# A change to a kernel

A Trainium2 kernel in raw Bass. Each change is traced through the code before it is run; then its result is given, and at the end why.

## The inputs

From the reference program:

~~~python
kernel_name = 'mk_gnn_ffn_d2_gnn_r8_4d6b20'
~~~

The reference program's inputs, by name, type and shape:

~~~text
x: float32 [1250, 512]
src: int32 [21250]
dst: int32 [21250]
L0_gnn_W: float32 [512, 512]
L0_gnn_b: float32 [512]
L0_gnn_gamma: float32 [512]
L0_gnn_beta: float32 [512]
L0_ffn_Wq: float32 [512, 1024]
L0_ffn_bq: float32 [1024]
L0_ffn_keys: float32 [8, 2, 256, 64]
L0_ffn_w_down: float32 [65536, 512]
L0_ffn_w_up: float32 [65536, 512]
L1_gnn_W: float32 [512, 512]
L1_gnn_b: float32 [512]
L1_ffn_W: float32 [8, 512, 512]
~~~

## The kernel

This version passes the check below. Parts that the changes do not touch are left out, as marked.

~~~python
from contextlib import ExitStack
import numpy as np
import concourse.bass as bass
from concourse import mybir
F32 = mybir.dt.float32
F16 = mybir.dt.float16
I32 = mybir.dt.int32
I16 = mybir.dt.int16
U32 = mybir.dt.uint32
ALU = mybir.AluOpType
ACT = mybir.ActivationFunctionType
AX = mybir.AxisListType
P = 128
N = 1250
D = 512
E = 21250
NT = -(-N // P)
NPAD = NT * P
LAST = N - (NT - 1) * P
FT = D // P
H = 8
NK = 256
HK = H * 8
# ... lines 24 to 34 left out
CODES = NT * WIN
# ... lines 36 to 43 left out
HALVES = {9 + i: (i // 2, i % 2) for i in range(2 * EARLY)}
PART_AFTER = {w: p for w, (p, half) in HALVES.items() if half}
TILES_OF = [2, 4, 6, 8, NT]
ORDER = ["x0", "x1", "x2", "w0", "x3", "w1", "x4", "x5", "hist", "x6", "degs", "w2", "x7", "w3", "x8", "w4", "x9", "w5"]
# ... lines 48 to 52 left out
GS = 2
SHARES = 2
NG = HK // GS
RING = 10
SPARE = P - LAST
HELD = -(-LAST // SPARE)
WIDTH = -(-HK // (HELD + 1))
OWN = HELD * WIDTH
GUESTS = HK - OWN
NG_LAST = OWN // GS
GROUPS = (NT - 1) * NG + NG_LAST
DB = 4
# ... lines 65 to 77 left out
NU = NT
class Places:
    def __init__(self, y_stats, y_inv, y_norm, y_copy, y_keep, queries, q_lag, scores, s_lag, m_lag, sums):
        self.y_stats, self.y_root, self.y_inv, self.y_norm, self.y_flip = y_stats, y_stats, y_inv, y_norm, y_norm
        self.y_copy, self.y_keep = y_copy, y_keep
        self.queries, self.q_copy = queries, [q + q_lag for q in queries]
        self.scores = scores
        self.s_copy = [s + s_lag for s in scores]
        self.maxes = [s + s_lag + m_lag for s in scores]
# ... lines 87 to 119 stand in the diff
BEGUN = {(NT - 1) * NG + 23 + u_: u_ for u_ in range(3)}
for q_ in range(3):
    WIDEN[(NT - 1) * NG + (15, 19, 21)[q_]] = 3 * PAIRED + q_
LAST_WIDE = 3 * (PAIRED + 1)
def widened(k, q, s, n):
    if q == LAST_WIDE - 1:
# ... lines 126 to 131 stand in the diff
    pass
def lay_out(nc, ctx, k):
    def sb(name, cols, dt=F32, rows=P):
        return ctx.enter_context(nc.sbuf_tensor(name, [rows, cols], dt))
# ... lines 136 to 143 left out
    k.yT = k.front[:, 8704:9216]
    k.qT = k.front[:, 9216:9728]
    k.gt = k.front[:, 9728:10240]
# ... lines 147 to 153 stand in the diff
    k.xT = k.big[:, 5120:10240]
    k.stage = k.big[:, 10240:11520]
    k.w0 = k.big[:, 12800:14848]
# ... lines 157 to 168 left out
    def spare(at, n, rows=P):
        return k.big[0:rows, 11520 + at:11520 + at + n]
# ... lines 171 to 188 left out
    hots = k.back[:, :].bitcast(F16)
# ... lines 190 to 194 left out
    k.hosts = k.wq[:, P:(1 + HELD) * P].rearrange("p (h c) -> p h c", c=P)
    k.both = k.wq[:, (1 + HELD) * P:(1 + 2 * HELD) * P].rearrange("p (h c) -> p h c", c=P)
    k.routes = k.wq[:, (1 + 2 * HELD) * P:(1 + 3 * HELD) * P]
# ... lines 198 to 200 left out
    k.w1 = [k.w1_all[:, f * D:(f + 1) * D] for f in range(FT)]
    k.share = k.AT[:, 10496 + FT * D:10496 + FT * D + P]
# ... lines 203 to 205 left out
    k.ones1 = k.y[:, P:2 * P]
    k.xb = [k.x[:, r * NPAD:r * NPAD + ROW] for r in range(XR)]
    k.ob = [k.outT[:, r * D:(r + 1) * D] for r in range(XR)]
# ... lines 209 to 214 stand in the diff
    k.qcol = sb("qcol", 2, rows=NS)
    k.qcoli = sb("qcoli", 1, I32, rows=NS)
    k.iota8 = sb("iota8", 8)
# ... lines 218 to 221 left out
    k.mm = sb("mm", 2, rows=NS)
    k.lh = sb("lh", 4, rows=NW)
# ... lines 224 to 242 left out
    k.yco = sb("yco", 4)
# ... lines 244 to 252 left out
    k.sc = [k.sca[:, :], k.pick[:, H * 64:2 * H * 64]]
# ... lines 254 to 288 left out
    k.at = piece(832, SLOTS)
    k.ati = piece(852, SLOTS).bitcast(I32)
    def ps(name, cols, dt=F32):
        return ctx.enter_context(nc.psum_tensor(name, [P, cols], dt))
# ... lines 293 to 301 stand in the diff
    k.S = k.acc[1][:, 0:1024].rearrange("p (c n) -> p c n", c=2)
    k.slot = [k.big[:, s * 1024:(s + 1) * 1024] for s in range(16)]
# ... lines 304 to 314 stand in the diff
    k.S1 = [banks[0][:, 0:NK], banks[5][:, 0:NK]]
def program(nc, x_d, xt_d, src_d, dst_d, w0t_d, par_d, wq_d, keys_d, wdu_d, w1_d, b1_d, we_d, out_d):
    k = Net()
    with ExitStack() as ctx:
        k.nc = nc
        lay_out(nc, ctx, k)
        def sem(name):
            return ctx.enter_context(nc.semaphore(name))
# ... lines 323 to 383 left out
        k.w1_centred = sem("w1_centred")
# ... lines 385 to 396 left out
        k.y_hosted = sem("y_hosted")
# ... lines 398 to 404 left out
        k.g_used = sem("g_used")
        k.tk_ready = sem("tk_ready")
        k.x1_done = sem("x1_done")
# ... lines 408 to 417 left out
        k.topk_done = sem("topk_done")
        k.idx_ready = sem("idx_ready")
        k.exp_in = sem("exp_in")
        k.exp_done = sem("exp_done")
        k.prob_ready = sem("prob_ready")
# ... lines 423 to 428 stand in the diff
        k.var4_ready = sem("var4_ready")
        k.sd4_ready = sem("sd4_ready")
# ... lines 431 to 450 left out
        k.landed = [ctx.enter_context(nc.semaphore(f"landed{r}")) for r in range(RING)]
# ... lines 452 to 470 left out
def sync_program(sp, k):
    sp.wait_ge(k.edges_pre, 1)
    full, even = (NS - 1) * SPAN, EVEN * SPAN
    for c, d in enumerate((k.dst_d, k.src_d)):
        cols = slice(c * SPAN, (c + 1) * SPAN)
        sp.dma_start(k.ei[0:EVEN, cols], d[0:even].rearrange("(q n) -> q n", n=SPAN)).then_inc(k.edges_in, 16)
    for c, d in enumerate((k.dst_d, k.src_d)):
        cols = slice(c * SPAN, (c + 1) * SPAN)
# ... lines 479 to 484 left out
    for c, (c0, n) in enumerate(CHUNKS):
# ... lines 486 to 506 left out
    sp.wait_ge(k.grp_done, GROUPS + RING)
    sp.wait_ge(k.x2_done, NT)
# ... lines 509 to 517 left out
    for r, at in enumerate(firsts):
# ... lines 519 to 535 left out
def pool_program(pool, k):
# ... lines 537 to 540 left out
    pool.memset(k.ident[:, :], 0.0)
# ... lines 542 to 550 left out
    pool.affine_select(out=k.ident[:, :], in_=k.ident[:, :], compare_op=ALU.not_equal, fill=1.0, base=0,
                       pattern=[[-1, P]], channel_multiplier=1)
    pool.affine_select(out=k.move, in_=k.move, compare_op=ALU.is_ge, fill=0.0, base=12 * WIN,
                       pattern=[[-4, 7 * WIN]], channel_multiplier=1)
# ... lines 555 to 560 stand in the diff
    pool.drain().then_inc(k.consts, 1)
    pool.memset(k.x[:, (NT - 1) * D:NT * D], 0.0).then_inc(k.xpad, 1)
    pool.memset(k.key[:, 2 * NS:KEYS], NOWHERE)
# ... lines 564 to 570 left out
    for t in range(NT):
        pool.tensor_scalar(k.dg[:, t * P:(t + 1) * P], k.ident[:, :], k.dri[:, t:t + 1], None, ALU.mult)
# ... lines 573 to 575 left out
    for t in range(NT):
        pool.wait_ge(k.at_done, (t + 1) * (P // WIN))
        pool.tensor_tensor(loops(t), loops(t), k.ident[:, :], ALU.add).then_inc(k.loops_done, 1)
    pool.wait_ge(k.sums_done, 1)
    for t in range(NT):
# ... lines 581 to 584 left out
        pool.tensor_tensor(loops(t), loops(t), k.ident[:, :], ALU.subtract)
# ... lines 586 to 589 left out
    pool.memset(k.share, 1.0 / D)
    pool.drain().then_inc(k.few_done, 1)
    for i in range(NT):
        if i == 0:
            pool.wait_ge(k.cleared, 16 * CLEARS)
        for g in range(groups_of(i)):
            if g == 0:
                pool.wait_ge(k.idx_ready, i + SHARES if i else 1)
            if i == 0 and g and g % (NG // SHARES) == 0:
                pool.wait_ge(k.idx_ready, g // (NG // SHARES) + 1)
            n = i * NG + g
            r = n % RING
            pool.wait_ge(k.grp_done, n + 1)
            for s in range(GS):
                j = g * GS + s
                pool.indirect_dma_start(
                    out=k.slot[r * GS + s], out_offset=None, in_=k.wdu_d,
# ... lines 607 to 623 left out
    pool.wait_ge(k.x2_done, NT)
# ... lines 625 to 640 left out
    for n, (a, b) in enumerate(BATCHES):
# ... lines 642 to 672 left out
    word, at, most = words[w % BATCH // 2], w % 2 * 2 * BITS, (1 << BITS) - 1
# ... lines 674 to 676 left out
def count_bank(k, w):
    return (k.banks[0], k.banks[1], k.tr[0], k.tr[1])[w % 4] if w >= FOUR_BANKS else k.banks[w % 2]
def column(eng, k, value, most):
    return k.nc.s_assert_within(eng.snap(value), 0, most,
                                skip_runtime_bounds_check_because="low <= row < NS, the looped row at most FIXED after it")
def XW_BANK(k, t):
    return k.banks[(3, 4, 5, 2)[t % 4]]
def act_program(act, k):
    copy = ACT.Copy
    act.wait_ge(k.iota_made, 1)
    act.activation(k.iota, k.iotai, copy)
    act.activation(k.iotaX, k.iotai[:, 0:P].unsqueeze(2).to_broadcast([P, P, BLOCK]), copy).then_inc(k.iota_ready, 1)
    def codes_of(table, bank):
        return act.activation(table[:, 0:2 * NS].rearrange("p (q b) -> p b q", b=2),
                              bank[:, 0:2 * NS].rearrange("p (b q) -> p b q", b=2), copy).then_inc(k.edgeT_done, 1)
    act.wait_ge(k.edgeT_ready, 1)
    codes_of(k.src16, k.banks[4])
    codes_of(k.lo16, k.tr[1])
    act.wait_ge(k.edgeT_ready, 2)
    codes_of(k.hi16, k.tr[0])
    codes_of(k.key, k.banks[5])
    act.wait_ge(k.wsum_psum, 1)
    act.activation(k.wmean, k.banks[2], copy, scale=1.0 / D).then_inc(k.wmean_ready, 1)
    def keep_counts(w):
        at = k.AT[:, :].rearrange("p (j c) -> p j c", c=NPAD)
        act.wait_ge(k.acc_ready, w + 1)
        act.activation(at[:, :, w * WIN:(w + 1) * WIN], count_bank(k, w)[:, 0:CODES].rearrange("p (j c) -> p j c", c=WIN),
                       copy).then_inc(k.at_done, 1)
    def xw(t):
        return k.xw[:, t * D:(t + 1) * D]
    def keep_xw(t):
        act.wait_ge(k.xw_psum, t + 1)
        if t < LATE:
            act.activation(xw(t), XW_BANK(k, t), copy).then_inc(k.xw_kept, 1)
        else:
            act.activation(xw(t), XW_BANK(k, t), copy, scale=k.comb[:, t:t + 1]).then_inc(k.xw_ready, 1)
    def scale_early():
        act.wait_ge(k.coef_ready, 1)
        act.drain()
        for t in range(LATE):
            act.activation(xw(t), xw(t), copy, scale=k.comb[:, t:t + 1]).then_inc(k.xw_ready, 1)
    def roots():
# ... lines 719 to 721 left out
        act.activation(k.rs[:, 0:NT], k.mv[:, NT:2 * NT], ACT.Sqrt, bias=k.eps[:, :]).then_inc(k.sd0_ready, 1)
    def spread(n):
        act.wait_ge(k.dinvB_psum, n)
        if n == 1:
            act.activation(k.dinvB[:, 0:512], k.tr[0][:, :], copy)
            act.activation(k.dinvB[:, 512:1024], k.tr[1][:, :], copy).then_inc(k.dinvB_ready, 1)
        else:
            act.activation(k.dinvB[:, 1024:NPAD], k.tr[0][:, 0:NPAD - 1024], copy).then_inc(k.dinvB_ready, 1)
# ... lines 730 to 746 left out
    def row_roots(o):
        act.wait_ge(k.bnvar_ready, o + 2)
        act.activation(k.bsd[:, o:o + 2], k.bmv[:, FT + o:FT + o + 2], ACT.Sqrt, bias=k.eps[:, :]).then_inc(k.bnsd_ready, 1)
        table_of(ACT.Gelu, o + 1)
        act.wait_ge(k.bn_ready, o // 2 + 1)
    def gelu(o, i0, i1):
        piece = k.outT[:, o * NPAD + i0 * P:o * NPAD + i1 * P]
        act.activation(piece, piece, ACT.Gelu, bias=k.bsc[:, FT + o:FT + o + 1],
# ... lines 755 to 765 left out
    def y_root(i):
        act.wait_ge(k.yvar_ready, i + 1)
        act.activation(k.tsd[:, 0:1], k.tmv[:, 2:3], ACT.Sqrt, bias=k.eps[:, :]).then_inc(k.ysd_ready, 1)
    def x_root(i):
        act.wait_ge(k.xvar_ready, i + 1)
        act.activation(k.tsd[:, 1:2], k.tmv[:, 3:4], ACT.Sqrt, bias=k.eps[:, :]).then_inc(k.xsd_ready, 1)
    def copy_yT(i):
        act.wait_ge(k.yt_ready, i + 1)
        act.activation(k.yT[:, :], k.YT, copy).then_inc(k.yT_done, 1)
    def y_norm(i):
        act.wait_ge(k.yco_ready, i + 1)
# ... lines 777 to 789 stand in the diff
        guests = k.ident[:, 0:HELD * SPARE].rearrange("p (h c) -> p h c", c=SPARE)
        act.wait_ge(k.q_ready, 4 * NT)
        act.activation(k.takes[:, 0:LAST], own, copy)
        act.activation(k.takes[:, LAST:P], k.ident[:, LAST:P], copy, scale=0.0)
        act.activation(k.hosts[:, :, 0:LAST], own.unsqueeze(1).to_broadcast([P, HELD, LAST]), copy, scale=0.0)
        act.activation(k.hosts[:, :, LAST:P], guests, copy)
        act.activation(k.both[:, :, 0:LAST], own.unsqueeze(1).to_broadcast([P, HELD, LAST]), copy)
        act.activation(k.both[:, :, LAST:P], guests, copy).then_inc(k.tables_ready, 1)
    def keep_routes():
        act.wait_ge(k.routes_psum, 1)
        act.activation(k.routes, k.RT, copy).then_inc(k.routes_ready, 1)
    def copy_q(i, c):
# ... lines 802 to 804 left out
        for h in (2 * c, 2 * c + 1):
            act.activation(k.qT[:, (h % 4) * P:(h % 4 + 1) * P], k.Q[:, (h % 4) * P:(h % 4 + 1) * P], ACT.Identity,
                           bias=k.par[:, 4 * FT + h:4 * FT + h + 1]).then_inc(k.qT_done, 1)
    def copy_scores(i, h):
        act.wait_ge(k.s_ready, i * H + h + 1)
        if i * H + h >= 2:
            act.wait_ge(k.topk_done, i * H + h - 1)
        act.activation(k.sc[h % 2].rearrange("p (c n) -> p c n", c=2), k.S[:, :, 0:NK], copy).then_inc(k.sc_ready, 1)
    def widen(q):
# ... lines 814 to 816 left out
        if q >= 2:
            act.wait_ge(k.g_ready, units_through(q - 2) if q < LAST_WIDE - 1 else PAIRED * NU)
        for s, j in enumerate(UNIT_TILES[q // 3]):
            ins = act.activation(widened(k, q, s, n), k.few[:, j * NPAD + c0:j * NPAD + c0 + n], copy)
        ins.then_inc(k.wide_ready, 1)
    def scale_sums(t):
        act.wait_ge(k.g_used, (PAIRED - 1) * NU + t + 1)
        piece = k.agg1[:, t * D:(t + 1) * D]
        act.activation(piece, piece, copy, scale=k.dri[:, NT + t:NT + t + 1]).then_inc(k.sums_scaled, 1)
    def copy_xf(i):
        act.wait_ge(k.x2_flipped, i + 1)
        if i >= 3:
            act.wait_ge(k.g_ready, ((i - 3) // 2 + 1) * NU)
        act.activation(k.g[i % 3], k.TK[i % 2], copy).then_inc(k.xf_ready, 1)
    def keep_g(i):
        act.wait_ge(k.g_psum, i + 1)
        act.wait_ge(k.hco_ready, i + 1)
        act.activation(k.g[i % 3], k.TK[i % 2], copy, scale=k.hco[:, 0:1]).then_inc(k.g_kept, 1)
# ... lines 835 to 837 left out
    def search_step(i, at, g):
        if g == at.y_root:
            y_root(i)
        if g == at.y_norm:
# ... lines 842 to 857 stand in the diff
                copy_xf(i - 1)
            if i and g == AfterTile(i).keep:
# ... lines 860 to 862 left out
            n = i * NG + g
# ... lines 864 to 868 left out
                tables()
            if i == NT - 2 and g == ROUTED:
# ... lines 871 to 883 stand in the diff
        act.wait_ge(k.s_ready, h + 1)
        if h >= 4:
            act.wait_ge(k.topk_done, h - 3)
        act.activation(k.sc[h // 2 % 2].rearrange("p (c n) -> p c n", c=2), k.S[:, :, 0:NK], copy).then_inc(k.sc_ready, 1)
# ... lines 888 to 896 left out
    keep_y(0)
# ... lines 898 to 907 left out
    for a, b in BATCHES:
        act.wait_ge(k.var4_ready, b)
        act.activation(k.rs[:, a:b], k.mv[:, NT + a:NT + b], ACT.Sqrt, bias=k.eps[:, :]).then_inc(k.sd4_ready, 1)
    def norm_z(m, r, use):
        act.wait_ge(k.zn_ready, m)
        act.wait_ge(k.loaded[r], use * 16 + 16)
        act.activation(k.zn[r % 2], k.xb[r][:, 0:D], ACT.Identity, bias=k.xb[r][:, D + 1:D + 2],
                       scale=k.xb[r][:, D:D + 1]).then_inc(k.zn_ready, 1)
    def copy_zT(m, par):
        act.wait_ge(k.zt_ready, m + 1)
        act.activation(k.zT[par][:, :], k.ZB[par], copy).then_inc(k.zT_done, 1)
# ... lines 919 to 928 left out
def dve_program(dve, k):
    def stats(tile, t):
# ... lines 931 to 945 left out
    dve.tensor_tensor(ed, ed, md, ALU.subtract)
    dve.tensor_tensor(es, es, ms, ALU.subtract)
# ... lines 948 to 961 left out
    dve.tensor_reduce(k.mask, k.ident[:, :].rearrange("p (s c) -> p c s", c=4), AX.X, ALU.add)
    def one_hots(out, codes, n, block):
        cols = slice(block * BLOCK, (block + 1) * BLOCK)
        return dve.tensor_tensor(out[:, 0:n, cols], codes[:, cols].unsqueeze(1).to_broadcast([P, n, BLOCK]),
                                 k.iotaX[:, 0:n, :], ALU.is_equal)
    def histogram_hots():
        dve.wait_ge(k.edgeT_done, 4)
        for block in range(4):
            cols = slice(block * BLOCK, (block + 1) * BLOCK)
# ... lines 971 to 976 left out
    def centered(f):
        dve.wait_ge(k.wmean_ready, 1)
        rows = k.w0[:, f * D:(f + 1) * D]
        dve.tensor_tensor(rows, rows, k.wmean, ALU.subtract).then_inc(k.wc_dve, 1)
# ... lines 981 to 1016 left out
    def marks(w, first, words, later):
# ... lines 1018 to 1021 left out
        for row in range(FIXED):
# ... lines 1023 to 1027 left out
        if (w + 2) % BATCH == 0 and w + 2 < NW:
            later = words_of(dve, k, w + 2)
        with dve.Fori(first, end) as row:
            col = column(dve, k, (row + shift) * 2, 2 * (NS - 1))
            half = dve.snap((row & 1) * (2 * CODES))
            dve.wait_ge(k.looped_used, row + 1)
# ... lines 1034 to 1039 left out
    def scaled_part(p):
# ... lines 1041 to 1044 left out
        dve.tensor_tensor(k.outT[:, o * NPAD + c0:o * NPAD + c0 + n], k.banks[2 + p % 4][:, 0:n], k.dinvB[:, c0:c0 + n],
# ... lines 1046 to 1051 left out
    def residual(t):
        tile = k.x[:, t * D:(t + 1) * D]
        dve.tensor_scalar(tile, tile, k.pq[:, t:t + 1], k.pq[:, NT + t:NT + t + 1], ALU.mult, ALU.subtract)
# ... lines 1055 to 1058 left out
    at = marks(0, 0, words, None)
    at = marks(1, *at)
    histogram_hots()
    at = marks(2, *at)
    dve.wait_ge(k.x_in, 48)
    for t in range(NT // 2):
        stats(k.x[:, t * D:(t + 1) * D], t)
    dve.wait_ge(k.hist_psum, 1)
    prod = k.prod.rearrange("p (h c) -> p h c", c=4)
    dve.tensor_tensor(prod, k.tr[0][:, 0:4 * NW].rearrange("p (h c) -> p h c", c=4),
# ... lines 1069 to 1072 left out
    for t in range(NT // 2, NT):
        stats(k.x[:, t * D:(t + 1) * D], t)
    dve.wait_ge(k.indeg_psum, 1)
    dve.tensor_scalar(k.deg[:, 0:NT], k.tr[1][:, 0:NT], 1.0, None, ALU.add)
    dve.tensor_scalar(k.deg[:, NT:2 * NT], k.tr[1][:, 0:NT], 1.0, None, ALU.max)
# ... lines 1078 to 1081 left out
    at = marks(3, *at)
# ... lines 1083 to 1091 left out
    for w in range(4, 9 + 2 * EARLY + 5):
# ... lines 1093 to 1096 left out
        for n, (c0, cols, w0) in enumerate(DEGREES[:-1]):
# ... lines 1098 to 1111 left out
    def row_scales(o):
        rows, shifts = slice(o, o + 2), slice(FT + o, FT + o + 2)
        bias, gamma, beta = (k.par[:, c * FT + o:c * FT + o + 2] for c in range(3))
        dve.drain()
        dve.tensor_tensor(k.bnm[:, rows], k.bmv[:, rows], bias, ALU.add)
        dve.drain()
        dve.tensor_tensor(k.bnm[:, rows], bias, k.bnm[:, rows], ALU.subtract)
        dve.wait_ge(k.bnsd_ready, o // 2 + 1)
        dve.reciprocal(k.bsd[:, rows], k.bsd[:, rows])
        dve.drain()
        dve.tensor_tensor(k.bsc[:, rows], k.bsd[:, rows], gamma, ALU.mult)
        dve.drain()
        dve.tensor_tensor(k.bsc[:, shifts], k.bnm[:, rows], k.bsc[:, rows], ALU.mult)
# ... lines 1125 to 1139 left out
        row_stats(o)
        row_stats(o + 1)
        row_scales(o)
# ... lines 1143 to 1149 stand in the diff
    def y_stats(i):
        dve.bn_stats(k.tst[:, 0:6], k.x[:, i * D:(i + 1) * D])
        dve.drain()
        dve.bn_aggr(k.tmv[:, 0:4:2], k.tst[:, 0:6]).then_inc(k.yvar_ready, 1)
    def y_inv(i):
        dve.wait_ge(k.ysd_ready, i + 1)
        inv = k.yco[:, i % 2 * 2:i % 2 * 2 + 1]
        dve.reciprocal(inv, k.tsd[:, 0:1])
        dve.drain()
        dve.scalar_tensor_tensor(k.yco[:, i % 2 * 2 + 1:i % 2 * 2 + 2], k.tmv[:, 0:1], -1.0, inv, ALU.mult,
# ... lines 1160 to 1167 stand in the diff
        dve.drain()
        dve.bn_aggr(k.tmv[:, 1:4:2], k.tst[:, 6:12]).then_inc(k.xvar_ready, 1)
    def x_inv(i):
        dve.wait_ge(k.xsd_ready, i + 1)
        dve.reciprocal(k.tsd[:, 3:4], k.tsd[:, 1:2])
        dve.drain()
        dve.tensor_tensor(k.hco[:, 0:1], k.tsd[:, 3:4], k.dri[:, i + 2 * NT:i + 2 * NT + 1], ALU.mult).then_inc(k.hco_ready, 1)
# ... lines 1175 to 1184 stand in the diff
        else:
            dve.tensor_tensor(piece, piece, bank, ALU.add).then_inc(k.g_used, 1)
    def maxes(i, h):
# ... lines 1188 to 1190 left out
    def finds(i, h):
# ... lines 1192 to 1195 left out
        ins.then_inc(k.topk_done, 1)
# ... lines 1197 to 1211 left out
    def codes():
        dve.drain()
        best = k.best[:, :].rearrange("p (h a) -> p h a", a=8)
        dve.tensor_tensor(k.sm[:, :].rearrange("p (h a) -> p h a", a=8), best,
                          best[:, :, 0:1].to_broadcast([P, H, 8]), ALU.subtract).then_inc(k.exp_in, 1)
# ... lines 1217 to 1225 left out
    def rows():
# ... lines 1227 to 1259 left out
    def search_step(i, at, g):
# ... lines 1261 to 1278 left out
        if g == at.rows:
            rows()
# ... lines 1281 to 1284 left out
    def tile(i):
        for g in range(groups_of(i)):
# ... lines 1287 to 1292 stand in the diff
                x_inv(i - 1)
            if n in UNIT_ADD:
                add_unit(UNIT_ADD[n])
            if n - 2 in LATER:
                add_gelu(LATER[n - 2])
# ... lines 1298 to 1301 left out
            r = n % RING
# ... lines 1303 to 1306 left out
            if g == 0:
                if i < NT - 1:
# ... lines 1309 to 1320 stand in the diff
    def first_pair(h):
        dve.wait_ge(k.sc_ready, h // 2 + 1)
# ... lines 1323 to 1329 left out
        ins.then_inc(k.topk_done, 1)
# ... lines 1331 to 1338 left out
        ins.then_inc(k.topk_done, 1)
    def first_part(b):
        hh = H // SHARES
        at, n = b * hh * 8, hh * 8
        heads = slice(at, at + n)
# ... lines 1344 to 1359 left out
        places = slice(2 * at, 2 * (at + n))
# ... lines 1361 to 1363 left out
        dve.tensor_copy(k.posf[:, places], k.posab[:, places])
        dve.drain()
        marked = k.pickh[:, 8 * 2 * at:8 * 2 * (at + n)]
        dve.tensor_tensor(marked.rearrange("p (j a) -> p j a", a=8),
                          k.posf[:, places].unsqueeze(2).to_broadcast([P, 2 * n, 8]),
# ... lines 1369 to 1374 left out
        dve.tensor_reduce(k.iab[:, places], marked.rearrange("p (j a) -> p j a", a=8), AX.X, ALU.add)
# ... lines 1376 to 1387 left out
    dve.tensor_tensor(k.sm[:, :].rearrange("p (h a) -> p h a", a=8), sums_of,
                      sums_of[:, :, 0:1].to_broadcast([P, H, 8]), ALU.subtract).then_inc(k.exp_in, 1)
# ... lines 1390 to 1393 left out
    dve.drain()
    for g in range(FIRST.y_stats, 0):
# ... lines 1396 to 1402 stand in the diff
    def row_scales(n):
        a, b = BATCHES[n]
        dve.wait_ge(k.sd4_ready, n + 1)
        inv = k.zxv[:, a:b, D:D + 1]
        mean = k.mv[:, a:b].unsqueeze(2)
        dve.reciprocal(inv, k.rs[:, a:b].unsqueeze(2))
        dve.tensor_tensor(k.z0[:, a:b].unsqueeze(2), k.zxv[:, a:b, 0:1], mean, ALU.subtract)
        dve.drain()
        dve.tensor_tensor(k.z0[:, a:b].unsqueeze(2), k.z0[:, a:b].unsqueeze(2), inv, ALU.mult)
        dve.scalar_tensor_tensor(k.zxv[:, a:b, D + 1:D + 2], mean, -1.0, inv, ALU.mult, ALU.mult)
# ... lines 1413 to 1442 left out
    for t in range(NT):
# ... lines 1444 to 1449 left out
        dve.scalar_tensor_tensor(k.zx[t][:, 0:D], k.F[t % 6], k.dri[:, NT + t:NT + t + 1],
                                 k.x[:, t * D:(t + 1) * D], ALU.mult, ALU.add).then_inc(k.x3_done, 1)
        dve.drain()
        stats(k.zx[t][:, 0:D], t)
# ... lines 1454 to 1460 left out
        for n, (a, b) in enumerate(BATCHES[:-1]):
# ... lines 1462 to 1493 left out
    dve.scalar_tensor_tensor(k.ati, k.at, -float(NT), k.begins, ALU.add, ALU.subtract)
# ... lines 1495 to 1529 left out
def pe_program(pe, k):
    ident = k.ident[:, :]
# ... lines 1532 to 1539 left out
    flip_codes(k.tr[1], k.emf[:, 0:SPAN]).then_inc(k.edgeT_ready, 1)
    pe.wait_ge(k.codes_ready, 2)
    flip_codes(k.tr[0], k.code[:, SPAN:2 * SPAN])
    flip_codes(k.banks[5], k.code[:, 0:SPAN]).then_inc(k.edgeT_ready, 1)
    for c in range(2):
        ins = pe.transpose(k.acc[0][0:NW, c * NS:(c + 1) * NS], k.ov[:, (2 + c) * NW:(3 + c) * NW],
                           k.ident[0:NS, 0:NS])
    ins.then_inc(k.lowT_ready, 1)
    pe.wait_ge(k.w_in, 16)
    for f in range(FT):
        ins = pe.matmul(k.banks[2], k.ones, k.w0[:, f * D:(f + 1) * D], start=(f == 0), stop=(f == FT - 1))
        if f == 1:
            pe.wait_ge(k.bounds_ready, 1)
            pe.matmul(k.banks[1][0:1, 0:NW], k.lh[:, 0:1], k.ident[0:NW, 0:NW], start=True, stop=True).then_inc(k.row_ready, 1)
# ... lines 1554 to 1586 left out
    def window(w, first, words, later):
# ... lines 1588 to 1598 left out
        if (w + 2) % BATCH == 0 and w + 2 < NW:
            later = words_of(pe, k, w + 2)
        with pe.Fori(first, end) as row:
            col = column(pe, k, (row + shift) * 2, 2 * (NS - 1))
            half = pe.snap((row & 1) * (2 * CODES))
            pe.wait_ge(k.looped_ready, row + 1)
# ... lines 1605 to 1611 left out
        return end, later if (w + 1) % BATCH == 0 else words, later
    def spread_roots(tiles):
        for t in tiles:
            ins = pe.matmul(k.tr[t // 4 % 2][:, (t % 4) * P:(t % 4 + 1) * P], k.ones, k.dg[:, t * P:(t + 1) * P],
                            start=True, stop=True)
        ins.then_inc(k.dinvB_psum, 1)
    def part(p, tiles):
# ... lines 1619 to 1626 left out
        for t in tiles:
            ins = pe.matmul(k.banks[2 + p % 4][:, 0:n], k.xw[:, t * D + o * P:t * D + (o + 1) * P],
# ... lines 1629 to 1635 left out
    at = 0, words_of(pe, k, 0), None
    for name in ORDER:
        if name[0] == "x":
            weighted(int(name[1:]))
        elif name[0] == "w":
# ... lines 1641 to 1643 left out
        elif name == "hist":
# ... lines 1645 to 1647 left out
    for w in range(6, NW):
        at = window(w, *at)
# ... lines 1650 to 1655 left out
        if w in HALVES:
            p, half = HALVES[w]
            part(p, range(half * NT // 2, (half + 1) * NT // 2))
    for w in range(NW, 9 + 2 * EARLY):
        p, half = HALVES[w]
        part(p, range(half * NT // 2, (half + 1) * NT // 2))
    for p in range(EARLY, len(PARTS)):
        part(p, range(NT))
    def flip_gelu(i, bank, rows):
        for o in rows:
            ins = pe.transpose(bank[:, o * P:(o + 1) * P], k.outT[:, o * NPAD + i * P:o * NPAD + (i + 1) * P], ident)
        return ins
    def unread(bank, rows, times):
        for _ in range(times):
            pe.matmul(bank, ident, rows, start=True, stop=True)
# ... lines 1671 to 1674 left out
    for i in range(4):
        flip_gelu(i, k.early[i], range(2))
    unread(k.YT, k.wq[:, 0:D], 1)
    for i in range(4):
        pe.wait_ge(k.gelu_done, 5 if i else 4)
        flip_gelu(i, k.early[i], range(2, FT)).then_inc(k.tk_ready, 1)
    def flip_y(i):
        pe.wait_ge(k.y_ready, i + 1)
        for f in range(FT):
            ins = pe.transpose(k.YT[:, f * P:(f + 1) * P], k.y[:, f * P:(f + 1) * P], ident)
# ... lines 1685 to 1695 left out
    def scores(i, h):
# ... lines 1697 to 1699 left out
        for c in range(2):
            half = slice(64 * c, 64 * c + 64)
            ins = pe.matmul(k.S[:, c, 0:NK], k.qT[half, (h % 4) * P:(h % 4 + 1) * P],
                            k.keys[half, h * NK:(h + 1) * NK], start=True, stop=True)
        ins.then_inc(k.s_ready, 1)
    def w1_means():
# ... lines 1706 to 1712 stand in the diff
        for f in range(FT):
            ins = pe.transpose(k.TK[i % 2][:, f * P:(f + 1) * P], k.x[:, i * D + f * P:i * D + (f + 1) * P], ident)
        ins.then_inc(k.x2_flipped, 1)
    def times_w1(i, f):
        if f == 0:
            pe.wait_ge(k.xf_ready, i + 1)
            if i == 0:
                pe.wait_ge(k.w1_centred, FT)
        ins = pe.matmul(k.TK[i % 2], k.g[i % 3][:, f * P:(f + 1) * P], k.w1[f], start=(f == 0), stop=(f == FT - 1))
        if f == FT - 1:
            ins.then_inc(k.g_psum, 1)
    def add_up(bank, j, t, begin, end):
# ... lines 1725 to 1727 left out
        return pe.matmul(bank, counts[:, t % 4 * P:(t % 4 + 1) * P], k.g[j % 3], start=begin, stop=end)
    def unit(n):
        pe.wait_ge(k.g_kept, UNIT_TILES[n // NU][-1] + 1)
# ... lines 1731 to 1740 stand in the diff
        pe.wait_ge(k.g_used, PAIRED * NU)
        pe.wait_ge(k.g_kept, NT - 1)
        if t >= 6:
            pe.wait_ge(k.x3_done, t - 5)
        add_up(k.F[t % 6], NT - 2, t, True, False)
    def route():
        pe.wait_ge(k.tables_ready, 1)
        pe.wait_ge(k.qT_done, NT * H)
        for h in range(HELD):
# ... lines 1750 to 1757 stand in the diff
    def host_rows():
        rows = k.iab[:, 0:HK]
        pe.wait_ge(k.rows_known, 1)
        pe.wait_ge(k.routes_ready, 1)
        pe.matmul(k.gather_psum, k.takes, rows[:, 0:OWN], start=True, stop=False)
        for h in range(HELD):
            ins = pe.matmul(k.gather_psum[:, h * WIDTH:(h + 1) * WIDTH], k.hosts[:, h, :], rows[:, HK - WIDTH:HK],
                            start=False, stop=(h == HELD - 1))
        ins.then_inc(k.rows_psum, 1)
    def host_weights():
# ... lines 1768 to 1770 left out
        for h in range(HELD):
            ins = pe.matmul(k.weight_psum[:, (h + 1) * WIDTH - GUESTS:(h + 1) * WIDTH], k.hosts[:, h, :], weights[:, OWN:HK],
                            start=False, stop=(h == HELD - 1))
        ins.then_inc(k.weights_psum, 1)
    def last_step(g):
# ... lines 1776 to 1782 stand in the diff
            host_weights()
        if g == LAST_HOST:
            pe.wait_ge(k.weights_kept, 1)
            host_y(range(HELD - 1, HELD))
# ... lines 1787 to 1793 left out
    def tile(i):
        for g in range(groups_of(i)):
            for j, at, place in at_search(i, g):
                search_step(j, at, place)
            n = i * NG + g
            if n == LAST_LATER + 3:
                w1_means()
            if n in LATER:
# ... lines 1802 to 1810 stand in the diff
                for f in range(FT):
                    if AfterTile(i).times[f] == g:
# ... lines 1813 to 1830 stand in the diff
        pe.wait_ge(k.qT_done, h + 1)
        if h == 1:
            pe.wait_ge(k.x1_done, 4)
        elif h % 2:
            pe.wait_ge(k.topk_done, h - 1)
        elif h:
            pe.wait_ge(k.sc_ready, h // 2)
        for c in range(2):
            half = slice(64 * c, 64 * c + 64)
            ins = pe.matmul(k.S1[c] if h % 2 else k.S[:, c, 0:NK], k.qT[half, (h % 4) * P:(h % 4 + 1) * P],
                            k.keys[half, h * NK:(h + 1) * NK], start=True, stop=True)
# ... lines 1842 to 1869 left out
        before = k.cnt[:, a * BINS:(a + 1) * BINS]
# ... lines 1871 to 1882 left out
    for t in range(NT):
# ... lines 1884 to 1887 left out
        add_up(k.F[t % 6], NT - 1, t, False, True).then_inc(k.g1_ready, 1)
# ... lines 1889 to 1892 left out
    unread(k.F[5], k.g[(NT - 1) % 3], 2)
    last_ranks()
    unread(k.F[5], k.g[(NT - 1) % 3], 9)
    pe.wait_ge(k.we_in, 16 * BINS)
    def flip_z(m, r):
        pe.wait_ge(k.zn_ready, m + 1)
        for f in range(FT):
            ins = pe.transpose(k.ZB[r % 2][:, f * P:(f + 1) * P], k.zn[r % 2][:, f * P:(f + 1) * P], ident)
        ins.then_inc(k.zt_ready, 1)
    def expert(m, r):
# ... lines 1903 to 1905 left out
        for f in range(FT):
            ins = pe.matmul(k.tr[r % 2][:, :], k.zT[r % 2][:, f * P:(f + 1) * P],
# ... lines 1908 to 1952 left out
~~~

## The check

Each version is built for the chip and then run in the instruction-level simulator with its race detector on. The run must end, and the outputs must be finite and agree with the reference within bounds. A version can fail by a data race, a semaphore race, a deadlock, NaN or inf, wrong values, a read of memory that it has not written, or a refusal by the build. The simulator fills memory that was never written with NaN and refuses most reads of bytes that still belong to an earlier tile. The race detector takes semaphore waits and drains, with what follows from them, as order. Queue order serves between TensorE's matmuls and transposes, except in the row-tile case below; on another engine it does not order a compute instruction's write after an earlier compute instruction's read, whatever the distance. It also counts as data races, when nothing orders them, two engines on one PSUM bank and 32-partition quadrant, reads included; two matmuls from different row tiles of one tiling mode into one bank and quadrant; and two Pool instructions in which different Q7 cores both read or both write the same 16 partitions, the cores being counted from each operand's start partition. A wait on an engine's compute instruction covers its earlier compute instructions. Most reads of SBUF or PSUM bytes last written under another tensor's name are refused, padding included.

## Change 1, to the kernel above

~~~diff
--- before.py
+++ after.py
@@ -87,33 +87,41 @@
         self.finds = [s + s_lag + m_lag + 1 for s in scores]
         self.sums, self.best, self.place, self.codes = sums, sums + 1, sums + 2, sums + 3
         self.match, self.rows, self.index, self.exps, self.softmax = sums + 4, sums + 5, sums + 6, sums + 5, sums + 11
-STEADY = Places(-36, -32, -32, -28, 2, [8 * c - 28 for c in range(4)], 4, [4 * h - 24 for h in range(H)], 4, 3, 13)
+STEADY = Places(-36, -31, -31, -28, 2, [8 * c - 28 for c in range(4)], 4, [4 * h - 24 for h in range(H)], 4, 3, 13)
 LATER = {2 + 3 * i: 4 + i for i in range(NT - 4)}
 LAST_LATER = max(LATER)
 FIRST = Places(-6, -4, -3, -1, 1, [0, 2, 6, 8], 1, [2 * h + 2 for h in range(H)], 1, 1, 19)
-FINAL = Places(-36, -32, -32, -28, 2, [8 * c - 28 for c in range(4)], 4, [4 * h - 24 for h in range(H)], 4, 3, 13)
+FINAL = Places(-36, -31, -31, -28, 2, [8 * c - 28 for c in range(4)], 4, [4 * h - 24 for h in range(H)], 4, 3, 13)
 FINAL.codes, FINAL.match, FINAL.rows, FINAL.index = 15, 16, 16, 17
 TABLES, ROUTES, ROUTED, HOSTS, LAST_HOST = 1, 4, 7, 12, 28
 GATHER, GATHERED, WEIGHT, WEIGHTED = 18, 20, 25, 27
 SECOND = Places(-28, -23, -21, -18, 2, [-18, -13, -9, -4], 4, [3 * h - 14 for h in range(H)], 3, 2, 14)
 def at_search(i, g):
     return [(i + a, FINAL if i + a == NT - 1 else (None, FIRST, SECOND, STEADY)[min(i + a, 3)], g - NG * (a - 1)) for a in (1, 2, 3) if i + a < NT and (a < 3 or i + a > 2)]
+def unit_bank(k, n):
+    p = n // NU
+    m = next(m_ for m_, n_ in UNIT_MM.items() if n_ == n)
+    return k.pair[1 if p == PAIRED - 1 else (m // NG - 1) % 2][1]
+def diag_of(k, n, s):
+    c = n % DB * GS + s
+    if n < (NT - 1) * NG:
+        return k.diag[:, c * P // 2:(c + 1) * P // 2]
+    return (k.sca if c < GS * DB // 2 else k.diag)[:, c * P % D:c * P % D + P]
 def groups_of(i):
     return NG if i < NT - 1 else NG_LAST
 class AfterTile:
     def __init__(self, i):
-        self.add, self.flip, self.stats, self.root, self.copy, self.inv = (9, 10, 10, 11, 12, 14) if i < NT - 1 else (8, 9, 9, 10, 11, 12)
+        self.fold, self.add, self.join = (7, 8, 9) if i < NT - 1 else (6, 7, 8)
+        self.flip, self.stats, self.root, self.copy, self.inv = (10, 10, 11, 12, 14) if i < NT - 1 else (9, 9, 10, 11, 12)
         self.times = [14, 15, 16, 17] if i < NT - 1 else [12, 12, 13, 13]
         self.keep = 20 if i < NT - 1 else 14
 UNIT_TILES = [(0, 1), (2, 3), (4, 5), (6, 7), (8, 9)]
 PAIRED = 4
-TWO_BANKS = (PAIRED - 1) * NU + 4
 UNIT_MM, UNIT_ADD, WIDEN = {}, {}, {}
 for p_ in range(PAIRED):
-    step_, add_ = (5, 6) if p_ < PAIRED - 1 else (3, 4)
     for u_ in range(NU):
-        m_ = (2 * p_ + 2) * NG + 22 + step_ * u_
-        UNIT_MM[m_], UNIT_ADD[m_ + add_] = p_ * NU + u_, p_ * NU + u_
+        m_ = (2 * p_ + 2) * NG + (22 + 3 * u_ if p_ == PAIRED - 1 or u_ < 3 else NG + 10 + 3 * (u_ - 3))
+        UNIT_MM[m_], UNIT_ADD[m_ + 3] = p_ * NU + u_, p_ * NU + u_
         if u_ % 4 == 0:
             WIDEN[m_ - 3] = 3 * p_ + u_ // 4
 SCALED = {(2 * PAIRED) * NG + 28 + 3 * u_: u_ for u_ in range(NU)}
@@ -126,6 +134,8 @@
         return k.qT[:, s * 256:s * 256 + n]
     at = q % 2 * 1024 + s * 512
     return k.wide[:, at:at + n]
+def units_ahead(i):
+    return sum(n < i * NG for n in UNIT_MM)
 def units_through(q):
     return q // 3 * NU + (4, 8, NU)[q % 3]
 class Net:
@@ -147,7 +157,8 @@
     k.h1bc = k.front[:, 10240:11264]
     k.back = sb("back", 2560)
     k.sca = k.back[:, 0:512]
-    k.diag = k.back[:, 512:1536]
+    k.diag = k.back[:, 512:1024]
+    k.fold = k.back[:, 1024:1536]
     k.pick = k.back[:, 1536:2560]
     k.b1 = k.qk[:, 4 * D:5 * D]
     k.xw = k.big[:, 0:5120]
@@ -209,6 +220,7 @@
     k.zT = [k.yT, k.gt]
     k.zn = [k.h1bc[:, 0:D], k.h1bc[:, D:2 * D]]
     k.ident = sb("ident", P)
+    k.ident64 = sb("ident64", P // 2)
     k.eps = sb("eps", 1)
     k.thr = sb("thr", NT)
     k.thri = sb("thri", NT, I32)
@@ -293,9 +305,10 @@
     k.acc = [ps(f"acc{s}", 3 * 512) for s in range(2)]
     k.tr = [ps(f"tr{s}", 512) for s in range(2)]
     k.banks = banks = [k.acc[s][:, b * 512:(b + 1) * 512] for s in range(2) for b in range(3)]
-    k.TK = [k.tr[0][:, :], k.tr[1][:, :]]
+    k.pair = [(k.tr[0][:, :], k.tr[1][:, :]), (banks[0], banks[5])]
+    k.TK = [k.pair[0][0], k.pair[1][0]]
     k.YT = banks[1]
-    k.G = [banks[0], banks[2]]
+    k.later, k.W = banks[5], banks[0]
     k.ZB = banks[0:2]
     k.RK = banks[4:6]
     k.Q = banks[1]
@@ -304,11 +317,10 @@
     k.slot += [k.AT[:, NT * NPAD // 2 + s * 1024:NT * NPAD // 2 + (s + 1) * 1024] for s in range(RING * GS - 16)]
     k.few = k.AT[:, 0:NT * NPAD // 2].bitcast(I16)
     k.few0 = k.wide[:, 0:NPAD // 2].bitcast(I16)
-    k.Y = [banks[2], banks[5]]
-    k.O = [k.tr[0][:, :], k.tr[1][:, :]]
-    k.Yh = [banks[3], banks[4], banks[5], banks[1]]
+    k.Y = banks[2]
+    k.Yh = [banks[3], banks[4], banks[2], banks[1]]
     k.RT = banks[1]
-    k.F = [k.tr[0][:, :], banks[2], banks[0], banks[3], banks[1], k.tr[1][:, :]]
+    k.F = [k.tr[0][:, :], k.tr[1][:, :], banks[5], banks[3], banks[1], banks[2]]
     k.gather_psum = banks[1][:, 0:OWN]
     k.weight_psum = banks[1][:, 128:128 + OWN]
     k.early = [k.tr[0][:, :], k.tr[1][:, :], banks[2], banks[0]]
@@ -423,6 +435,7 @@
         k.inner_ready = sem("inner_ready")
         k.diag_ready = sem("diag_ready")
         k.grp_done = sem("grp_done")
+        k.folded = sem("folded")
         k.x2_done = sem("x2_done")
         k.g1_ready = sem("g1_ready")
         k.x3_done = sem("x3_done")
@@ -555,6 +568,7 @@
     pool.drain()
     pool.affine_select(out=k.move, in_=k.move, compare_op=ALU.is_ge, fill=0.0, base=3 - 12 * WIN,
                        pattern=[[4, 7 * WIN]], channel_multiplier=-1)
+    pool.tensor_tensor(k.ident64[:, :], k.ident[:, 0:P // 2], k.ident[:, P // 2:P], ALU.add)
     pool.tensor_copy(k.thr[:, :], k.thri[:, :])
     pool.tensor_copy(k.iota8[:, :], k.iota8i[:, :])
     pool.tensor_copy(k.iota8h[:, :], k.iota8i[:, :])
@@ -777,13 +791,11 @@
         act.activation(k.y[:, :], k.x[:, i * D:(i + 1) * D], ACT.Identity, bias=k.yco[:, i % 2 * 2 + 1:i % 2 * 2 + 2],
                        scale=k.yco[:, i % 2 * 2:i % 2 * 2 + 1]).then_inc(k.y_ready, 1)
     def keep_y(i):
-        if i >= 2:
-            act.wait_ge(k.inner_ready, (i - 1) * NG)
-        elif i:
-            act.wait_ge(k.topk_done, H)
+        if i:
+            act.wait_ge(k.inner_ready, i * NG)
         else:
             act.wait_ge(k.x1_done, 4)
-        act.activation(k.Y[i % 2], k.x[:, i * D:(i + 1) * D], ACT.Identity, bias=k.yco[:, i % 2 * 2 + 1:i % 2 * 2 + 2],
+        act.activation(k.Y, k.x[:, i * D:(i + 1) * D], ACT.Identity, bias=k.yco[:, i % 2 * 2 + 1:i % 2 * 2 + 2],
                        scale=k.yco[:, i % 2 * 2:i % 2 * 2 + 1]).then_inc(k.y_kept, 1)
     def tables():
         own = k.ident[:, 0:LAST]
@@ -842,16 +854,23 @@
             y_norm(i)
         if g == at.y_copy:
             copy_yT(i)
-        if g == at.y_keep and i < NT - 1:
-            keep_y(i)
         if g in at.q_copy:
             copy_q(i, at.q_copy.index(g))
         if g in at.s_copy:
             copy_scores(i, at.s_copy.index(g))
         if g == at.exps:
             exps(i)
+    def fold(i):
+        act.wait_ge(k.grp_done, (i + 1) * NG + RING)
+        if i:
+            act.wait_ge(k.x2_done, i)
+        a, b = k.pair[i % 2]
+        act.activation(k.fold[0:P // 2, :], a[P // 2:P, :], copy)
+        act.activation(k.fold[P // 2:P, :], b[0:P // 2, :], copy).then_inc(k.folded, 1)
     def tile(i):
         for g in range(groups_of(i)):
+            if i and g == AfterTile(i).fold:
+                fold(i - 1)
             if i and g == AfterTile(i).root:
                 x_root(i - 1)
             if i and g == AfterTile(i).copy:
@@ -871,13 +890,14 @@
                 keep_routes()
             if i == NT - 1 and g == 0:
                 act.wait_ge(k.routes_ready, 1)
+            if g == NG - 1 and i < NT - 2:
+                keep_y(i + 1)
             act.wait_ge(k.inner_ready, n + 1)
             act.wait_ge(k.grp_done, n + 1 - DB + RING)
             for s in range(GS):
                 j = g * GS + s
-                c = (n % DB) * GS + s
-                to = k.ident[:, :] if i < NT - 1 else k.routes[:, j // WIDTH * P:(j // WIDTH + 1) * P]
-                ins = act.activation(k.diag[:, c * P:(c + 1) * P], to, ACT.Relu,
+                to = k.ident64[:, :] if i < NT - 1 else k.routes[:, j // WIDTH * P:(j // WIDTH + 1) * P]
+                ins = act.activation(diag_of(k, n, s), to, ACT.Relu,
                                      scale=k.inner[:, j:j + 1])
             ins.then_inc(k.diag_ready, 1)
     def first_scores(h):
@@ -1143,7 +1163,7 @@
     def add_gelu(i):
         dve.wait_ge(k.tk_ready, i + 1)
         tile = k.x[:, i * D:(i + 1) * D]
-        dve.tensor_tensor(tile, tile, k.early[i] if i < 4 else k.TK[1], ALU.add).then_inc(k.x1_done, 1)
+        dve.tensor_tensor(tile, tile, k.early[i] if i < 4 else k.later, ALU.add).then_inc(k.x1_done, 1)
     add_gelu(0)
     dve.memset(k.tmv[:, :], 1.0)
     dve.drain()
@@ -1160,8 +1180,19 @@
                                  ALU.mult).then_inc(k.yco_ready, 1)
     def x_add(i):
         dve.wait_ge(k.grp_done, i * NG + groups_of(i) + RING)
+        for half, bank in enumerate(k.pair[i % 2]):
+            rows = slice(half * P // 2, (half + 1) * P // 2)
+            tile = k.x[rows, i * D:(i + 1) * D]
+            dve.tensor_tensor(tile, tile, bank[rows, :], ALU.add)
+    def x_join(i):
+        dve.drain()
+        dve.wait_ge(k.folded, i + 1)
         tile = k.x[:, i * D:(i + 1) * D]
-        dve.tensor_tensor(tile, tile, k.O[i % 2], ALU.add).then_inc(k.x2_done, 1)
+        dve.tensor_tensor(tile, tile, k.fold[:, :], ALU.add).then_inc(k.x2_done, 1)
+    def last_add():
+        dve.wait_ge(k.grp_done, GROUPS + RING)
+        tile = k.x[:, (NT - 1) * D:NT * D]
+        dve.tensor_tensor(tile, tile, k.TK[(NT - 1) % 2], ALU.add).then_inc(k.x2_done, 1)
     def x_stats(i):
         dve.drain()
         dve.bn_stats(k.tst[:, 6:12], k.x[:, i * D:(i + 1) * D])
@@ -1175,10 +1206,10 @@
     def center_w1():
         dve.wait_ge(k.share_psum, 1)
         for f in range(FT):
-            dve.tensor_tensor(k.w1[f], k.w1[f], k.G[0], ALU.subtract).then_inc(k.w1_centred, 1)
+            dve.tensor_tensor(k.w1[f], k.w1[f], k.W, ALU.subtract).then_inc(k.w1_centred, 1)
     def add_unit(n):
         piece = k.agg1[:, n % NU * D:(n % NU + 1) * D]
-        bank = k.G[n % 2 if n >= TWO_BANKS else 0]
+        bank = unit_bank(k, n)
         dve.wait_ge(k.g_ready, n + 1)
         if n < NU:
             dve.tensor_copy(piece, bank).then_inc(k.g_used, 1)
@@ -1287,6 +1318,8 @@
             n = i * NG + g
             if i and g == AfterTile(i).add:
                 x_add(i - 1)
+            if i and g == AfterTile(i).join:
+                x_join(i - 1)
             if i and g == AfterTile(i).stats:
                 x_stats(i - 1)
             if i and g == AfterTile(i).inv:
@@ -1309,12 +1342,14 @@
                     dve.wait_ge(k.y_kept, i + 1)
                 else:
                     dve.wait_ge(k.y_hosted, 2)
+            if i == NT - 1 and g == 2 * WIDTH // GS:
+                dve.wait_ge(k.y_hosted, 3)
             dve.wait_ge(k.landed[r], (n // RING + 1) * (16 * GS))
             for s in range(GS):
                 j = g * GS + s
                 row = k.slot[r * GS + s][:, 0:D]
                 ins = dve.tensor_tensor_reduce(
-                    out=row, in0=row, in1=k.Y[i % 2] if i < NT - 1 else k.Yh[j // WIDTH],
+                    out=row, in0=row, in1=k.Y if i < NT - 1 else k.Yh[j // WIDTH],
                     scale=k.prob[:, (i % 2) * HK + j:(i % 2) * HK + j + 1], scalar=0.0, op0=ALU.mult, op1=ALU.add,
                     accum_out=k.inner[:, j:j + 1])
             ins.then_inc(k.inner_ready, 1)
@@ -1396,7 +1431,7 @@
         search_step(1, FIRST, g)
     for i in range(NT):
         tile(i)
-    x_add(NT - 1)
+    last_add()
     x_stats(NT - 1)
     x_inv(NT - 1)
     dve.drain()
@@ -1706,7 +1741,7 @@
         pe.wait_ge(k.w1_in, 16)
         pe.wait_ge(k.few_done, 1)
         for f in range(FT):
-            ins = pe.matmul(k.G[0], k.share, k.w1[f], start=(f == 0), stop=(f == FT - 1))
+            ins = pe.matmul(k.W, k.share, k.w1[f], start=(f == 0), stop=(f == FT - 1))
         ins.then_inc(k.share_psum, 1)
     def flip_x2(i):
         pe.wait_ge(k.x2_done, i + 1)
@@ -1731,10 +1766,8 @@
         if n == 0:
             pe.wait_ge(k.w1_centred, FT)
         if n:
-            pe.wait_ge(k.g_used, n - 1 if n > TWO_BANKS else n)
-        if n == TWO_BANKS:
-            pe.wait_ge(k.inner_ready, (NT - 1) * NG)
-        bank = k.G[n % 2 if n >= TWO_BANKS else 0]
+            pe.wait_ge(k.g_used, n)
+        bank = unit_bank(k, n)
         add_up(bank, 2 * (n // NU), n % NU, True, False)
         add_up(bank, 2 * (n // NU) + 1, n % NU, False, True).then_inc(k.g_ready, 1)
     def begin_rows(t):
@@ -1750,8 +1783,9 @@
             ins = pe.matmul(k.RT[:, h * P:(h + 1) * P], k.both[:, h, :], ident, start=True, stop=True)
         ins.then_inc(k.routes_psum, 1)
     def host_y(places):
-        pe.wait_ge(k.inner_ready, (NT - 2) * NG)
         pe.wait_ge(k.sc_ready, NT * H)
+        if 2 in places:
+            pe.wait_ge(k.inner_ready, (NT - 1) * NG)
         for h in places:
             ins = pe.matmul(k.Yh[h], k.both[:, h, :], k.y[:, :], start=True, stop=True)
         ins.then_inc(k.y_hosted, 1)
@@ -1776,7 +1810,7 @@
         if g == ROUTES:
             route()
         if g == HOSTS:
-            host_y(range(HELD - 1))
+            host_y(range(2))
         if g == GATHER:
             host_rows()
         if g == WEIGHT:
@@ -1802,9 +1836,12 @@
                 if n == 2:
                     pe.wait_ge(k.gelu_done, 7)
                 pe.wait_ge(k.x1_done, LATER[n])
-                flip_gelu(LATER[n], k.TK[1], range(FT)).then_inc(k.tk_ready, 1)
+                flip_gelu(LATER[n], k.later, range(FT)).then_inc(k.tk_ready, 1)
             if i == 1 and g == 0:
                 pe.wait_ge(k.x1_done, NT)
+                pe.wait_ge(k.w1_centred, FT)
+            if i == NT - 1 and g == 2:
+                host_y(range(2, 3))
             if i and g == AfterTile(i).flip:
                 flip_x2(i - 1)
             if i:
@@ -1813,18 +1850,28 @@
                         times_w1(i - 1, f)
             if i >= 2 and g == 0:
                 pe.wait_ge(k.g_kept, i - 1)
+                if i < NT - 1 and units_ahead(i):
+                    pe.wait_ge(k.g_used, units_ahead(i))
             if i == NT - 2:
                 last_step(g)
             if n in UNIT_MM:
+                pe.wait_ge(k.x2_done, i)
                 unit(UNIT_MM[n])
             if n in BEGUN:
                 begin_rows(BEGUN[n])
             pe.wait_ge(k.diag_ready, n + 1)
             for s in range(GS):
                 row = k.slot[(n % RING) * GS + s][:, D:2 * D]
-                c = ((n % DB) * GS + s) * P
-                ins = pe.matmul(k.O[i % 2], k.diag[:, c:c + P], row,
-                                start=(g == 0 and s == 0), stop=(g == groups_of(i) - 1 and s == GS - 1))
+                diag = diag_of(k, n, s)
+                if i == NT - 1:
+                    ins = pe.matmul(k.TK[i % 2], diag, row,
+                                    start=(g == 0 and s == 0), stop=(g == groups_of(i) - 1 and s == GS - 1))
+                    continue
+                for half, bank in enumerate(k.pair[i % 2]):
+                    rows = slice(half * P // 2, (half + 1) * P // 2)
+                    to = (half + s) % 2 * P // 2
+                    ins = pe.matmul(bank[to:to + P // 2, :], diag[rows, :], row[rows, :],
+                                    start=(g == 0), stop=(g == NG - 1))
             ins.then_inc(k.grp_done, 1)
     pe.sem_inc(k.grp_done, RING)
     def first_scores(h):
~~~

### Trace

**Step 1. The hunks in order.**
- Places: `STEADY` and `FINAL` move y_inv and y_norm from -32 to -31. New `unit_bank` and `diag_of`; `AfterTile` gains `fold` and `join`; the `UNIT_MM`/`UNIT_ADD` schedule changes; `TWO_BANKS` goes.
- `units_ahead` is added.
- SBUF: `k.diag` shrinks to `back[512:1024]`, `k.fold` takes `back[1024:1536]`, and `ident64` is new.
- PSUM: `k.pair` = (tr0,tr1),(banks0,banks5); `TK` = tr0, banks0; `later` = banks5; `W` = banks0; `Y` = banks2. `Yh` and `F` are rearranged, `G` and `O` go.
- Semaphore `folded`; Pool writes `ident64`.
- ACT: `keep_y` moves to g = NG-1, `fold` is added, diagonals become 64 columns wide before the last tile.
- DVE: `x_add` is split, `x_join` and `last_add` are new, plus a wait on `y_hosted` 3.
- PE: units wait `x2_done, i`, `host_y` is split, and group matmuls become 64x64 quarters.

**Step 2. Constants.** N=1250 gives NT=10, LAST=98, SPARE=30, HELD=4, WIDTH=13, OWN=52. HK=64 and GS=2 give NG=32, NG_LAST=26, GROUPS=314. RING=10, DB=4, NU=10, PAIRED=4.

**Step 3. Do the quarter matmuls compute the old sum?** For s=0, half 0 writes a[0:64] and half 1 writes b[64:128]. For s=1, `(half + s) % 2` gives a[64:128] and b[0:64]. Row half 0 always writes bank a and half 1 bank b, so different row tiles never share a bank. `start=(g == 0)` for both s clears only its own quadrants, which the Trainium skill's PSUM page describes as per bank and quadrant. `x_add` takes a[0:64] and b[64:128]; `fold` takes a[64:128] into rows 0-63 and b[0:64] into rows 64-127. The sum is complete. ACT and DVE read different quadrants of each bank, so no collision follows.

**Step 4. `ident64`.** It adds `ident[:, 0:64]` and `ident[:, 64:128]`, giving an identity in each 64-row half. A `pool.drain()` stands before the preceding select, and `ident` was written earlier still; `pool.drain().then_inc(k.consts, 1)` follows. Closed.

**Step 5. `Y` in a single bank.** `keep_y(i+1)` runs on ACT at g=31 of tile i and waits `inner_ready, (i+1)*32`, which covers every DVE read of tile i. DVE at g=0 of the next tile waits `y_kept, i + 1`. y_inv(i+2) now falls at g=1 of tile i, behind that wait, so `yco[i % 2]` is not overwritten under `keep_y(i)`. The last call is i=7, `keep_y(8)`; tile 9 uses `Yh`. Sound.

**Step 6. Last-tile diagonals.** For n=290, c=4,5 take diag[0:256], last read by groups 284 and 285; the wait is grp_done 297, so groups through 286 are finished. For n=291, diag[256:512] overlaps 286 and 287, and the wait covers 287. n=288, 289 use `sca`, whose DVE readers precede `inner_ready`. This holds.

**Step 7. Early banks.** `later`=banks5 is first written at n=2, after `diag_ready` 2, which follows DVE's reading of `S1[1]`. Tile 1 takes banks0 and banks5 after `x1_done, NT` and `w1_centred, FT`. The DVE place of `center_w1` is left out and carries no weight here.

**Step 8. Units in ordinary tiles.** p=0: m = 86, 89, 92 in tile 2, then 106..124 in tile 3. At n=106, i=3 and g=10; the new wait is `x2_done, 3`, produced by `x_join(2)` at DVE tile 3, g=9. The matching add is at 109, g=13, after the join. ACT folds at g=7. The order is satisfiable, and p=1 (150..156, 170..188) and p=2 (214..220, 234..252) have the same offsets.

**Step 9. Units of p=3.** m = 256 + 22 + 3u: 278, 281, 284, 287 in tile 8 (256..287), then 290, 293, ..., 305 in tile 9 (288..313). Does the same wait fit there? At n=290, i=9 and g=2, `UNIT_MM[290]` = 34, and PE executes `pe.wait_ge(k.x2_done, i)` with value 9 before `unit(34)`.

The printed increments of `x2_done` are one per `x_join` and one in `last_add`. Joins of tiles 0..7 give 8; the ninth is `x_join(8)`, placed in DVE's `tile(9)` at `AfterTile(9).join` = 8. The ten in total agree with `sp.wait_ge(k.x2_done, NT)`.

**Step 10. Can DVE reach g=8 of tile 9 while PE stands at n=290?** Pool is not the obstacle: 290 groups are done, grp_done = 300, and Pool may issue through n=299. ACT can also go on: n=293 needs grp_done 294-4+10 = 300, and then `fold(8)` at g=6 needs 298 and x2_done 8.

On DVE, however, `UNIT_ADD[290 + 3]` = 34, so at n=293, g=5, `if n in UNIT_ADD: add_unit(UNIT_ADD[n])` runs. It executes `dve.wait_ge(k.g_ready, n + 1)` with 35. The 35th increment belongs to `unit(34)`, the very unit PE has not begun. Since g=5 comes before g=7 (`x_add(8)`) and g=8 (`x_join(8)`), DVE never gives x2_done 9.

**Step 11. Any way round the cycle?** PE waits for DVE's join; DVE waits for PE's unit. Both waits stand unconditionally in straight queue order. `begin_rows` and `host_y(range(2, 3))` supply neither semaphore, and ACT increments neither. The bank used, banks5, was emptied by tile 7's join, so 8 would already describe its release; the code asks for 9. The cycle closes on every schedule.

**Step 12. Remaining place.** `y_hosted` reaches 2 in tile 8 (g=12 and g=28) and 3 at tile 9 g=2, ahead of the unit on PE, while DVE asks at g=13. No trouble there.

**Step 13. Weighing.** The quarter matmuls, the fold and the single `Y` bank trace as correct, and no earlier race or illegal operand appears in the printed lines. The certain fault is the cycle in tile 9: PE at n=290 on `x2_done` 9, DVE at n=293 on `g_ready` 35. The forecast is a deadlock, with ACT, Pool and SP left waiting behind the two.

Verdict before the run: it deadlocks (chance of passing: 3 in 100).

### Result

The version deadlocked.

~~~text
DeadlockException: Deadlock detected!
simulate(): machine quiescent with 17 timeline(s) still parked — deadlock:
  core 0 I-111: parked on SemWait { wait: SyncWait { sync_type: semaphore, id: 204, ant_name: Some("grp_done"), wait_mode: sem_ge_imm, wait_value: Some(324), wait_reg: None }, receive_overhead_ns: 0 }
  core 0 I-11457: parked on SemWait { wait: SyncWait { sync_type: semaphore, id: 183, ant_name: Some("g_ready"), wait_mode: sem_ge_imm, wait_value: Some(35), wait_reg: None }, receive_overhead_ns: 7 }
  core 0 I-18850: parked on SemWait { wait: SyncWait { sync_type: semaphore, id: 206, ant_name: Some("x2_done"), wait_mode: sem_ge_imm, wait_value: Some(9), wait_reg: None }, receive_overhead_ns: 12 }
[cut]
~~~

## Trying a fix

Steps 9 to 11 found this cycle. `x2_done` 9 is PE's wait before `unit(34)` at n=290, `g_ready` 35 is DVE's in `add_unit(34)` at n=293, and `grp_done` 324 is SP's tail. The message is cut there. The repair caps the count at 8, as tile 9 never accumulates in `banks[5]`.

~~~diff
--- before.py
+++ after.py
@@ -1856,5 +1856,5 @@
                 last_step(g)
             if n in UNIT_MM:
-                pe.wait_ge(k.x2_done, i)
+                pe.wait_ge(k.x2_done, min(i, NT - 2))
                 unit(UNIT_MM[n])
             if n in BEGUN:
~~~

Count 8 comes from `x_join(7)`, after DVE and ACT have read tile 7's halves of `banks[5]`. Tile 8 accumulates in the `tr` banks and tile 9 in `banks[0]`, so the release still holds, and `g_used` orders later units. DVE can then pass n=293 and reach its join at n=296, before PE's flip at n=297. The remaining risk is a second fault at the tail, in left-out lines that use the rearranged banks or `k.y`. Chance of passing: 77 in 100.

The patched version passed the check.

The passing run confirms that a count of 8 ends the wait and that no second fault lay behind it in the simulator; the patched version was not run on a chip. The patch cures the fault and gives up no part of the change, and no other printed place needs the cap. "tile 9 never accumulates in `banks[5]`" holds only for its group sums: `unit_bank` gives units 34 to 39 that bank during tile 9.

## Why change 1 failed

The rule comes from the code: a wait needs an increment that does not itself depend on anything behind that wait. The earlier kernel's printed `unit` and its call waited on `g_kept`, `w1_centred`, `g_used` and, once, `inner_ready`, with no direct wait on `x2_done`, so this cycle, which closes on PE's wait for `x2_done` 9 before `unit(34)`, was not there.

A chip would hang too (not run): the Trainium skill's page on debugging hangs names an unsatisfiable set of semaphore waits as a cause.

The trace in hindsight. Steps 9 to 11 decided it, and step 11 already named the count that the patched version uses.

Step 10 is false in one aside: "ACT can also go on: n=293 needs grp_done 294-4+10 = 300, and then `fold(8)` at g=6". At n=293 ACT first waits for `inner_ready` 294. DVE stops in `add_unit` before the reduces of that group, so ACT never reaches g=6. The cycle is unaffected.

Step 7 says that the left-out place of `center_w1` carries no weight. The verdict did not rest on it, but the new `pe.wait_ge(k.w1_centred, FT)` before tile 1 does: it ends only if DVE reaches `center_w1` without first needing PE's work behind that wait. The printed lines do not settle this; the passing run shows that the wait ends.

To carry over. When a wait keyed to a tile index is added before some work, compute its value in every tile in which that work runs, a specially scheduled last tile included, and check that the engine giving the increment does not first wait, directly or through another engine, for anything behind that wait.
